# A change to a kernel

A Trainium2 kernel in raw Bass for eight cores. Each change is traced through the code before it is run; then its result is given, and at the end why.

## The kernel

This version passes the check below. Parts that the changes do not touch are left out, as marked.

~~~python
import numpy as np
import concourse.bass as bass
import concourse.mybir as mybir
from concourse.bass_utils import run_bass_kernel_spmd
F32 = mybir.dt.float32
BF16 = mybir.dt.bfloat16
F16 = mybir.dt.float16
F8 = mybir.dt.float8e4
I8 = mybir.dt.int8
AF = mybir.ActivationFunctionType
ALU = mybir.AluOpType
AXX = mybir.AxisListType.X
NB, L, D, S = 2, 8192, 1024, 16
# ... lines 14 to 17 left out
KD = D // 128
# ... lines 19 to 23 left out
NT = 17
# ... lines 25 to 27 left out
NCK = 16
CPAST, NC = 48, 65
RV = 18
TC = 410
NTC = 5
NOWN = NTC
RUNS = [None] * NOWN + [(4 * i, 4 * i + 4) for i in range(12)]
NRUN = len(RUNS)
ROWT = TLOC + 127
NQ = 129
NZ = 8
GROUPS = [(mi, n) for n in range(NTC) for mi in range(3)] + [(mi, n) for mi in range(3, NZ) for n in range(NTC)]
GROUP_OF = {g: i for i, g in enumerate(GROUPS)}
LAST = [max(i for i, g in enumerate(GROUPS) if g[0] == mi) for mi in range(NZ)]
NITEM = NTC * KD
# ... lines 43 to 64 stand in the diff
TILES = [3, 4, 4, 3, 2]
FIRST = [0, 3, 7, 11, 14]
COLS = [128 * n for n in TILES]
PASS_OF = [p for p in range(NPASS) for _ in range(TILES[p])]
# ... lines 69 to 78 left out
class Signal:
# ... lines 80 to 84 left out
    def up(self, *key, by=1):
        self.n += by
        self.found[key] = self.n
        self.found["end"] = self.n
        return self.sem, by
    def dma(self, *key):
        return self.up(*key, by=16)
    def at(self, *key):
        return self.sem, self.known.get(key, 1)
    def last(self):
        return self.sem, self.n
    def end(self):
        return self.sem, self.known.get("end", 1)
def build_program():
    _, known = write_program({})
    nc, _ = write_program(known)
    return nc
def write_program(known):
    nc = bass.Bass("TRN2", target_bir_lowering=False)
    signals = {}
    def sig(name):
        if name not in signals:
            signals[name] = Signal(nc, name, known)
        return signals[name]
# ... lines 109 to 112 left out
    d_xr = DT("x_rev_t", [128, KD * NC * 128])
    d_wnat = DT("w_in_x", [128, KD * D])
# ... lines 115 to 156 left out
    def at(name, shape, dt_, size):
        addr = place[0]
        place[0] = (addr + size + 31) // 32 * 32
        return nc.alloc_sbuf_tensor_at(name, shape, dt_, offset=addr)
    base = place[0]
    sb_rawt = at("f_rawt", [128, 2 * 512], F32, 4096)
    sb_u = at("f_u", [128, S * NC], F32, S * NC * 4)
    sb_dbc = at("f_dbc", [128, D], F32, D * 4)
    rows_at, stat_at = nc.lookup_mloc(sb_rawt).addr, nc.lookup_mloc(sb_dbc).addr
    sb_rowt = nc.alloc_sbuf_tensor_at("f_rowt", [128, ROWT], F32, offset=rows_at)
    assert rows_at + ROWT * 4 <= stat_at + 512
# ... lines 168 to 173 stand in the diff
    sb_first = at("f_first", [128, 128], F32, 512)
    sb_sh1 = at("f_sh1", [128, 128], F32, 512)
    sb_sel = at("f_sel", [128, RV], F32, RV * 4)
    sb_i01 = at("f_i01", [128, NQ], F32, NQ * 4)
    sb_pcol = at("f_pcol", [128, 1], F32, 4)
    sb_zc = at("f_zc", [128, NC], F32, NC * 4)
# ... lines 180 to 185 left out
    sb_la = at("f_la", [128, 128], F32, 512)
# ... lines 187 to 190 left out
    sb_raw = at("f_raw", [128, NC * RV], F32, NC * RV * 4)
    sb_col = at("f_col", [128, 12 * NC], F32, 12 * NC * 4)
    keep = place[0]
    sb_xh = at("f_xh", [128, KD * XR], BF16, KD * XR * 2)
# ... lines 195 to 200 stand in the diff
    zone_b = place[0]
    sb_xr = at("f_xr", [128, 2 * KD * 512], F32, 2 * KD * 512 * 4)
    sb_h = over("f_h", [128, S * 512], F32, zone_b)
    zone_a = place[0]
    sb_sq = at("f_sq", [128, KD * 512], F32, KD * 512 * 4)
    sb_pk = over("f_pk", [128, 2 * 2048], F32, zone_a)
    zone3 = place[0]
    sb_xt = at("f_xt", [128, 2 * KD * TC], F32, 2 * KD * TC * 4)
# ... lines 209 to 218 left out
    sb_q2 = at("f_q", [128, 8 * NQ], F32, 8 * NQ * 4)
# ... lines 220 to 286 left out
    ps = [psum[:, i * 512:(i + 1) * 512] for i in range(8)]
    psq = ps[6].bitcast(F16)
    ident, cwb, colw = sb_id.ap(), sb_cw.ap(), sb_colw.ap()
    wxh, wxl = sb_wxh.ap(), sb_wxl.ap()
    la, a128, dt, c12, mg, raw = sb_la.ap(), sb_a128.ap(), sb_dt.ap(), sb_c12.ap(), sb_mg.ap(), sb_raw.ap()
# ... lines 292 to 298 left out
    def capd(dram_ap, off, dims):
        return bass.AP(dram_ap.tensor, off, dims)
    def caps(h, off, dims):
        return bass.AP(h.ap().tensor, off, dims)
# ... lines 303 to 311 left out
    def u_sc(c0, c1):
        return caps(sb_u, c0, [[S * NC, 128], [NC, S], [1, c1 - c0]])
    def c_over_s(h, width, off, n):
        return caps(h, off, [[width, 128], [0, S], [1, n]])
    def s_over_c(h, width, off, n):
        return caps(h, off, [[width, 128], [1, S], [0, n]])
# ... lines 318 to 343 stand in the diff
    WRLD, WS_V, WS_A = [sig("wraw_loaded0"), sig("wraw_loaded1")], sig("wsplit_vector"), sig("wsplit_scalar")
    WR2LD = [sig(f"wraw2_loaded{k}") for k in range(3)]
    WM_V = sig("wscaled_vector")
    WI_T, WI_A, XZ = sig("win_tensor"), sig("win_scalar"), [sig(f"xz_stored{k}") for k in range(3)]
    LAB, P_A, G_T, G_V = [sig("logat_bc0"), sig("logat_bc1")], sig("p_scalar"), sig("g_tensor"), sig("g_vector")
    AM_T, AM_V, AMST, TOLD = sig("am_tensor"), sig("am_vector"), sig("am_stored"), sig("toep_loaded")
    Q_A, Q_T, XM_T, XM_V = sig("q_scalar"), sig("q_tensor"), sig("xmean_tensor"), sig("xmean_vector")
    XMST, XMLD, SH_T, SH_V = sig("xmean_stored"), sig("xmean_loaded"), sig("shift_tensor"), sig("shift_vector")
# ... lines 352 to 356 left out
    PKLD = [sig("wabs_loaded0"), sig("wabs_loaded1")]
# ... lines 358 to 363 left out
    QW_T, QW_V, QW_A = sig("wquant_tensor"), sig("wquant_vector"), sig("wquant_scalar")
# ... lines 365 to 428 left out
    def hs_tile(i, half):
        h, step, width = ((sb_ha, 512, 16 * 512), (sb_hx, XR // 2, 16 * XR // 2))[half]
# ... lines 431 to 448 left out
    def sync(e):
        for t, d in ((sb_vec, d_vec), (sb_la, d_alog)):
# ... lines 451 to 464 stand in the diff
        e.dma_start(out=s_am[:, 0:128], in_=d_zpad).then_inc(*AMST.dma())
        e.wait_ge(*SU_V.at("lat"))
        for dc in range(KD):
# ... lines 468 to 475 stand in the diff
                    s_wr(e, j)
            e.wait_ge(*WI_A.at("out", i))
            e.dma_start(out=capd(s_sz, mi * 128 * TLOC + n * TC, [[TLOC, 128], [1, TC]]),
                        in_=sb_o.ap()[:, (i % 3) * TC:(i % 3) * TC + TC]).then_inc(*XZ[i % 3].dma(i))
            if i + 1 in AT_P:
                for s in AT_P[i + 1]:
                    if s == 0:
                        e.wait_ge(*LATST.end())
                        e.wait_ge(*XN_V.end())
# ... lines 485 to 544 left out
        for t in range(16):
# ... lines 546 to 552 left out
            if t in (1, 5, 9):
                p = (t + 3) // 4
                e.wait_ge(*F_T.at("mm", p, KH - 1))
                if p == 1:
                    e.wait_ge(*XQST[0].at(6))
                    e.wait_ge(*LN_A.at("xq", 16))
                    e.dma_start(out=capd(s_xq, 6 * 128 * KD * WU + 128, [[KD * WU, 128], [WU, KD], [1, 2]]),
                                in_=caps(sb_xq16, 0, [[2 * KD, 128], [2, KD], [1, 2]])).then_inc(*XQST[1].dma(7))
                    e.wait_ge(*XQST[1].at(7))
                s_xqld(e, p + 1)
        for t in range(14, 16):
            e.wait_ge(*H_V.at("out", t))
            e.dma_start(out=capd(d_out, t * 128 * D, [[D, 128], [1, D]]),
                        in_=sb_x2t.ap()[:, (t % 2) * D:(t % 2) * D + D]).then_inc(*OUT[t % 2].dma(t))
        e.wait_ge(*OUT[0].end())
        e.wait_ge(*OUT[1].end())
# ... lines 569 to 577 stand in the diff
    def wr_of(j):
        return sb_wr2.ap() if wr_slot(j) == 2 else sb_wr.ap()[:, wr_slot(j) * D:wr_slot(j) * D + D]
    def wr_loaded(j):
        return (WRLD if j < 8 else WR2LD)[wr_slot(j)].at(j)
    def s_wr(e, j):
        if j > 1:
            e.wait_ge(*WS_V.at(j - 2))
        e.dma_start(out=wr_of(j), in_=d_win[8 + j]).then_inc(*WRLD[j % 2].dma(j))
# ... lines 586 to 605 left out
    def s_xqld(e, p):
        c, n = 0, width(p)
        while c < n:
            v, o = divmod(128 * FIRST[p] + 2 - 384 + c, WU)
            m = min(WU - o, n - c)
            e.dma_start(out=caps(sb_xq, c, [[KD * WX, 128], [WX, KD], [1, m]]),
                        in_=capd(s_xq, v * 128 * KD * WU + o, [[KD * WU, 128], [WU, KD], [1, m]])).then_inc(*XQLD[p % 2].dma(p))
            c += m
    def tensor(e):
        e.wait_ge(*VECLD.end())
        e.wait_ge(*SU_V.at("dt"))
        e.matmul(ps[7][:, 0:8], ones_bc, dt[:, 0:8], start=True, stop=True).then_inc(*SU_T.up("dtsum"))
        t_sums(e)
# ... lines 619 to 634 stand in the diff
                     start=True, stop=True).then_inc(*SU_T.up("m"))
        e.wait_ge(*SU_V.at("mg"))
        t_run(e, 0)
        t_ab(e, 0)
# ... lines 639 to 644 stand in the diff
            if mi == 0:
                e.wait_ge(*XN_V.at("lo", n, 1))
            if i > 2:
                e.wait_ge(*WI_A.at("out", i - 3))
            for pi in range(3):
# ... lines 650 to 670 stand in the diff
                e.wait_ge(*RN_V.end())
# ... lines 672 to 674 left out
            if i in AT_G:
                for s in AT_G[i]:
# ... lines 677 to 683 stand in the diff
            if i == AT_WSUM:
                t_wsum(e, 1)
            if i == AT_TOEP:
# ... lines 687 to 739 left out
        for half in range(2):
# ... lines 741 to 795 left out
            e.wait_ge(*GT_V.at("lo", tile_item(t)))
# ... lines 797 to 805 left out
    def t_wsum(e, wi):
        e.wait_ge(*QW_V.at("sum", wi))
        e.matmul(ps[5][:, 498 + wi:499 + wi], ones_bc, colw[:, wi:wi + 1], start=True, stop=True).then_inc(*QW_T.up("sum", wi))
    def qbank(s):
# ... lines 810 to 821 stand in the diff
        for k in range(KD):
            g = k % 4
            e.wait_ge(*RN_A.at("sq", v, k // 4))
            e.matmul(run_bank(v)[32 * g:32 * g + 32, 0:n], sb_sq1.ap(), sb_sq.ap()[:, k * 512:k * 512 + n],
                     start=False, stop=k > 3, tile_position=(0, 32 * g)).then_inc(*RN_T.up("sq", v, k // 4))
# ... lines 827 to 830 left out
    def t_run(e, v):
# ... lines 832 to 861 stand in the diff
        for jc in range(KD):
            e.matmul(ps[5][:, 416:432], col_bc(vc("bc", jc)), sb_m.ap()[:, jc * 16:jc * 16 + 16], start=jc == 0,
                     stop=False).then_inc(*SH_T.up())
        for ic in range(KD):
            e.matmul(ps[5][:, 416:432], col_bc(vc("binx", ic)), sb_wbt.ap()[:, ic * 32:ic * 32 + 16], start=False,
                     stop=ic == KD - 1).then_inc(*SH_T.up("c12"))
    def t_shift(e):
        e.wait_ge(*CO_V.at("past"))
        for f in range(2):
            for j, (mat, c0) in enumerate(((sb_sh1.ap(), CPAST), (col_first(), CPAST - 1))):
                e.matmul(ps[5][:, 310 + f * NT:310 + (f + 1) * NT], mat, cc((R1, TM)[f], c0, c0 + NT),
                         start=j == 0, stop=j == 1).then_inc(*SH_T.up("xc"))
# ... lines 874 to 880 stand in the diff
    def t_ab(e, n):
        e.wait_ge(*SC_G.at(n))
        if n:
            e.wait_ge(*AB_A.at(n - 1))
        for f in range(2):
            for i, c, j, m in PIECES:
                o = f * 4 * NTC + n * 4 + i
                e.matmul(ps[6 + f][:, c:c + m], col_bc(sb_cab.ap()[:, o:o + 1]), ident[:, j:j + m],
                         start=True, stop=True).then_inc(*AB_T.up(n))
    def t_g(e, s):
# ... lines 891 to 896 left out
        for dc in range(KD):
            e.matmul(ps[6 + s % 2][:, dc * 64:dc * 64 + 64], sb_p.ap()[:, (s % 2) * D + dc * 128:(s % 2) * D + dc * 128 + 128],
                     caps(sb_u, s * NC, [[S * NC, 128], [1, 64]]), start=True, stop=True).then_inc(*G_T.up(s))
    def t_q(e, q, h):
# ... lines 901 to 903 left out
        for d4 in range(4):
            dc = h * 4 + d4
# ... lines 906 to 912 stand in the diff
                         tile_position=(0, 32 * g)).then_inc(*Q_T.up(n))
# ... lines 914 to 922 left out
        last = FIRST[p] + TILES[p]
# ... lines 924 to 992 left out
    def vector(e):
# ... lines 994 to 1014 left out
            e.tensor_scalar(sl, sl, dt[:, 8 + dc:9 + dc], None, op0=ALU.mult).then_inc(*SU_V.up("la"))
# ... lines 1016 to 1024 left out
        e.tensor_copy(sb_lat.ap(), ps[6][:, 0:128]).then_inc(*SU_V.up("lat"))
        e.wait_ge(*SU_T.at("mt"))
        for jh in range(2):
            e.tensor_copy(sb_mt.ap()[:, jh * 512:jh * 512 + 512], ps[3 + jh]).then_inc(*SU_V.up("mt", jh))
        e.wait_ge(*SU_T.at("m"))
        e.wait_ge(*RN_T.at("ones", 0))
        for jc in range(KD):
            e.tensor_scalar(mg[:, jc * 32:jc * 32 + 16], ps[5][:, jc * RV:jc * RV + 16], dt[:, 16:17], vc("gc", jc),
                            op0=ALU.mult, op1=ALU.mult).then_inc(*SU_V.up())
        e.wait_ge(*SU_V.last())
        e.tensor_copy(caps(sb_mgz, 0, [[KD * 32, 128], [32, KD], [1, 16]]), caps(sb_mg, 0, [[KD * 32, 128], [32, KD], [1, 16]])
                      ).then_inc(*SU_V.up("mg"))
# ... lines 1037 to 1084 stand in the diff
            if i == AT_COLS:
                e.wait_ge(*CONST.end())
                e.wait_ge(*SELLD.end())
                v_cols(e, 0, NC, "past")
# ... lines 1089 to 1091 left out
            if i == AT_DBC:
                e.tensor_tensor(sb_dsb.ap(), vc("dsk", 0, KD), vc("binx", 0, KD), op=ALU.mult).then_inc(*DB_V.up())
                e.wait_ge(*DB_T.end())
                for k in range(2):
                    e.tensor_copy(sb_dbc.ap()[:, k * 512:k * 512 + 512], ps[3 + k]).then_inc(*DB_V.up("row"))
# ... lines 1097 to 1102 stand in the diff
            if i == AT_WCT + 4:
                v_wcstack(e)
            if i == AT_WSUM:
                v_wsum(e, 1)
                v_wscales(e, 1)
            if i == AT_TOEP:
                e.wait_ge(*XM_T.end())
                for q in range(4):
                    e.tensor_copy(sb_xmt.ap()[:, q * NQ:q * NQ + NQ], qbank(q * 4)[:, 0:NQ]).then_inc(*XM_V.up())
                v_bout(e)
            if i == AT_TOEP + 2:
# ... lines 1114 to 1203 left out
    def v_wcstack(e):
        s, x = sb_wcs.ap(), sb_wc32.ap()
        e.wait_ge(*RN_V.end())
# ... lines 1207 to 1213 left out
    def v_xmstack(e):
        s, x = sb_xms.ap(), sb_xm32.ap()
        e.wait_ge(*XMLD.end())
# ... lines 1217 to 1229 stand in the diff
    def v_wscales(e, wi):
        e.wait_ge(*QW_T.at("sum", wi))
        si, sw = wscale(2 * wi - 2), wscale(2 * wi - 1)
        e.tensor_scalar(si, ps[5][:, 498 + wi:499 + wi], 1.0 / (DH * D), 1e-5, op0=ALU.mult, op1=ALU.max
                        ).then_inc(*QW_V.up())
        e.wait_ge(*QW_V.last())
        e.reciprocal(sw, si).then_inc(*QW_V.up("scale", wi))
        e.wait_ge(*QW_V.last())
# ... lines 1238 to 1247 left out
    def v_rawt(e, v, key="rawt"):
        n = run_x(v)[3]
        e.wait_ge(*(RN_T.at("x", 0) if v == 0 and key == "rawt" else RN_T.at("sq", v, 1)))
        if v == 0 and key == "rawt":
            e.wait_ge(*SC_T.at(0))
# ... lines 1253 to 1279 stand in the diff
        e.tensor_tensor(c(VAR), c(MU), c(MU), op=ALU.mult).then_inc(*CO_V.up())
        e.wait_ge(*CO_V.last())
        e.tensor_tensor(c(VAR), c(E2), c(VAR), op=ALU.subtract).then_inc(*CO_V.up())
        e.wait_ge(*CO_V.last())
        e.tensor_scalar(c(V1), c(VAR), EPS, None, op0=ALU.add).then_inc(*CO_V.up())
        e.wait_ge(*CO_V.last())
        e.reciprocal(c(V1), c(V1)).then_inc(*CO_V.up("i1", key))
# ... lines 1287 to 1289 left out
        e.tensor_scalar(c(V2), c(VAR2), EPS, None, op0=ALU.add).then_inc(*CO_V.up())
        e.wait_ge(*CO_V.last())
        e.reciprocal(c(V2), c(V2)).then_inc(*CO_V.up("i2", key))
        e.wait_ge(*CO_A.at(key))
# ... lines 1294 to 1296 left out
        e.scalar_tensor_tensor(c(CB), c(MU), -1.0, c(CA), op0=ALU.mult, op1=ALU.mult).then_inc(*CO_V.up(key))
    def v_u(e):
        e.wait_ge(*CO_V.last())
# ... lines 1300 to 1306 stand in the diff
        e.tensor_tensor(r, c_over_s(sb_col, 12 * NC, CBZ * NC, NC), s_over_c(sb_c12, 32, 0, NC), op=ALU.mult
                        ).then_inc(*CO_V.up())
        e.wait_ge(*CO_V.last())
        e.tensor_tensor(u, u, r, op=ALU.add).then_inc(*CO_V.up())
        e.wait_ge(*CO_V.last())
        e.tensor_tensor(r, c_over_s(sb_zc, NC, 0, NC), s_over_c(sb_c12, 32, 16, NC), op=ALU.mult).then_inc(*CO_V.up())
        e.wait_ge(*CO_V.last())
        e.tensor_tensor(u, u, r, op=ALU.add).then_inc(*CO_V.up("u"))
    def v_wlo(e, j):
        e.wait_ge(*WS_A.at(j))
        e.tensor_tensor(split_of(j, 1), wr3(j), split_of(j, 0), op=ALU.subtract).then_inc(*WS_V.up(j))
    def wr3(j):
        return wr_of(j).rearrange("p (k m) -> p k m", k=KD)
    def split_of(j, part):
        if j < 8:
            return caps((sb_xh, sb_xl)[part], (j % 3) * 128, [[KD * XR, 128], [XR, KD], [1, 128]])
# ... lines 1323 to 1330 stand in the diff
        e.wait_ge(*AB_A.at(n))
        for k in range(4 * hh, 4 * hh + 4):
            x = x_of(n, k)
            e.scalar_tensor_tensor(x, x, vc("gc", k), ab_of(n, 0), op0=ALU.mult, op1=ALU.mult).then_inc(*XN_V.up())
            e.wait_ge(*XN_V.last())
            e.scalar_tensor_tensor(x, ab_of(n, 1), vc("gc", k), x, op0=ALU.mult, op1=ALU.add).then_inc(*XN_V.up("xk", n, k))
        XN_V.found[("x", n, hh)] = XN_V.n
    def v_normlo(e, n, hh):
        for k in range(4 * hh, 4 * hh + 4):
            e.wait_ge(*XN_A.at(n, k))
            e.scalar_tensor_tensor(xs(1, k, n * TC, TC), x_of(n, k), vc("bc", k), xs(0, k, n * TC, TC),
                                   op0=ALU.add, op1=ALU.subtract).then_inc(*XN_V.up("lo", n, hh))
# ... lines 1343 to 1352 left out
    def pk_of(c):
        return sb_pk.ap()[:, (c % 2) * 2048:(c % 2) * 2048 + 2048]
# ... lines 1355 to 1374 left out
        e.tensor_tensor(y_unit(1, q), y_slot(q), y_unit(0, q), op=ALU.subtract).then_inc(*GT_V.up("lo", q))
# ... lines 1376 to 1446 left out
        for half in range(2):
# ... lines 1448 to 1465 left out
        for half in range(2):
# ... lines 1467 to 1470 left out
    def v_ffn2_out(e, t):
# ... lines 1472 to 1475 left out
        e.scalar_tensor_tensor(x, pair(b), rs, x, op0=ALU.mult, op1=ALU.add).then_inc(*H_V.up("stt", t))
        H_V.found[("out", t)] = H_V.n
    def scalar(e):
        e.wait_ge(*VECLD.end())
        e.activation(dt[:, 0:8], vc("ldt", 0, 8), AF.Exp).then_inc(*SU_A.up("dt"))
        e.activation(la, la, AF.Exp).then_inc(*SU_A.up("ea"))
        a_sq(e, 0)
        e.wait_ge(*SU_V.at("la"))
        e.activation(la, la, AF.Exp).then_inc(*SU_A.up("abar"))
        e.wait_ge(*SU_V.at("clip"))
        e.activation(la, la, AF.Ln).then_inc(*SU_A.up("ln"))
# ... lines 1487 to 1503 stand in the diff
                e.wait_ge(*XZ[i % 3].at(i - 3))
            e.activation(sb_o.ap()[:, (i % 3) * TC:(i % 3) * TC + TC], ps[i % 3][:, 0:TC], AF.Silu, bias=vc("binz", mi)
                         ).then_inc(*WI_A.up("out", i))
# ... lines 1507 to 1521 stand in the diff
            if i in AT_P:
                for s in AT_P[i]:
                    e.wait_ge(*LAB[s % 2].at(s))
                    if s > 1:
# ... lines 1526 to 1545 stand in the diff
            a_gatehi(e, q)
            if q < NCC:
                a_wsign(e, q)
            if q in ITEM_SPLIT:
                a_whi(e, ITEM_SPLIT[q])
# ... lines 1551 to 1614 left out
    def a_quant(e, t):
# ... lines 1616 to 1619 left out
        e.activation(sb_q.ap()[0:h, (t % 3) * D:(t % 3) * D + D], sb_cc.ap()[0:h, :], AF.Copy, scale=sc(KK, t)[0:h, :],
                     bias=HALF16).then_inc(*LN_A.up("q", t))
    def a_wabs(e, wi, c, ck, col):
# ... lines 1623 to 1635 stand in the diff
        e.activation(cc(R1, c0, c1), cc(V1, c0, c1), AF.Sqrt).then_inc(*CO_A.up())
        e.wait_ge(*CO_V.at("i2", key))
        e.activation(cc(V2, c0, c1), cc(V2, c0, c1), AF.Sqrt).then_inc(*CO_A.up(key))
    def a_whi(e, j):
        e.wait_ge(*wr_loaded(j))
        if 2 < j < 8:
            e.wait_ge(*WI_T.at(LAST[j - 3]))
# ... lines 1643 to 1648 stand in the diff
        e.activation(split_of(j, 0), wr3(j), AF.Copy).then_inc(*WS_A.up(j))
    def a_ab(e, n):
        e.wait_ge(*AB_T.at(n))
        if n > 1:
            e.wait_ge(*XN_V.at("x", n - 2, 1))
        for f in range(2):
            e.activation(ab_of(n, f), ps[6 + f][:, 0:TC], AF.Copy).then_inc(*AB_A.up(n))
    def a_xn(e, n, hh):
        for k in range(4 * hh, 4 * hh + 4):
            e.wait_ge(*XN_V.at("xk", n, k))
            e.activation(xs(0, k, n * TC, TC), x_of(n, k), AF.Identity, bias=vc("bc", k)).then_inc(*XN_A.up(n, k))
# ... lines 1660 to 1751 left out
    def a_ffn2(e, t):
        x = sb_x2t.ap()[:, (t % 2) * D:(t % 2) * D + D]
        e.wait_ge(*H_G.at("nb", t))
        e.wait_ge(*X2LD[t % 2].at(t))
# ... lines 1756 to 1779 stand in the diff
                e.wait_ge(*WS_V.at(7))
            elif j == 10:
# ... lines 1782 to 1784 left out
            e.dma_start(out=wr_of(j), in_=d_win[j - 8] if j < 16 else d_wout[:, (j - 16) * D:(j - 15) * D]
                        ).then_inc(*WR2LD[wr_slot(j)].dma(j))
# ... lines 1787 to 1833 left out
        for p in range(2, NPASS):
# ... lines 1835 to 1840 left out
            g_ffn2(e, AT_END[p])
# ... lines 1842 to 1854 stand in the diff
        e.wait_ge(*SC_G.last())
        e.tensor_tensor(var, nm, nm, op=ALU.mult).then_inc(*SC_G.up())
        e.wait_ge(*SC_G.last())
        e.tensor_tensor(var, stat(1), var, op=ALU.subtract).then_inc(*SC_G.up())
        e.wait_ge(*SC_G.last())
        e.tensor_scalar(r1, var, EPS, None, op0=ALU.add).then_inc(*SC_G.up())
        e.wait_ge(*SC_G.last())
        e.tensor_tensor(r1, r1, root, op=ALU.pow).then_inc(*SC_G.up())
        e.wait_ge(*SC_G.last())
        e.tensor_tensor(t, var, r1, op=ALU.mult).then_inc(*SC_G.up())
        e.wait_ge(*SC_G.last())
        e.tensor_tensor(t, t, r1, op=ALU.mult).then_inc(*SC_G.up())
        e.wait_ge(*SC_G.last())
        e.tensor_scalar(t, t, EPS, None, op0=ALU.add).then_inc(*SC_G.up())
        e.wait_ge(*SC_G.last())
        e.tensor_tensor(t, t, root, op=ALU.pow).then_inc(*SC_G.up())
        e.wait_ge(*SC_G.last())
        e.tensor_tensor(ca, r1, t, op=ALU.mult).then_inc(*SC_G.up())
        e.wait_ge(*SC_G.last())
        e.tensor_tensor(cb, nm, ca, op=ALU.mult).then_inc(*SC_G.up(n))
# ... lines 1875 to 1891 left out
    def g_ln(e, t, which):
        h = tile_rows(t)
        f, key = ((RS4, "m0"), (KK, "m1"))[which]
# ... lines 1895 to 1945 left out
def host_inputs(inputs):
# ... lines 1947 to 1980 left out
    for core in range(8):
# ... lines 1982 to 1984 left out
        lo = max(t0 - 1, 0)
# ... lines 1986 to 2011 left out
~~~

## The check

Each version is built for the chip and then run in the instruction-level simulator with its race detector on. The run must end, and the outputs must be finite and agree with the reference within bounds. A version can fail by a data race, a semaphore race, a deadlock, NaN or inf, wrong values, a read of memory that it has not written, or a refusal by the build. The simulator fills memory that was never written with NaN and refuses most reads of bytes that still belong to an earlier tile.

## Change 1, to the kernel above

~~~diff
--- before.py
+++ after.py
@@ -43,22 +43,35 @@
 WU = 256
 XR = 2560
 XROW = 2 * XR
-RUN_AT = (5, 6, 7, 8, 9, 9, 10, 11, 12, 13, 13, 14)
-SQ_AT = (4, 5, 6, 7, 8, 9, 9, 10, 11, 12, 13, 13)
-def those(places, i):
-    return [NOWN + p for p, at in enumerate(places) if at == i]
-AT_SHIFT = 20
-AT_COLS = 16
-AT_DBC = 17
-AT_P = {18 + j: (2 * j, 2 * j + 1) for j in range(8)}
-AT_G = {19 + j: (2 * j, 2 * j + 1) for j in range(8)}
-AT_AM = 27
-AT_Q = {27 + j: (j // 2, j % 2) for j in range(8)}
-AT_QM = {28 + j: (j // 2, j % 2) for j in range(8)}
-AT_WCT = 17
-AT_TOEP = 36
-AT_ABS = {16 + c: c for c in range(NCK)}
-AT_WSUM = 32
+RUN_AT = {0: 6, 1: 3, 2: 7, 3: 4}
+RUN_AT.update({4 + j: 8 + j for j in range(9)})
+SQ_AT = {i - 1: v for i, v in RUN_AT.items() if i}
+CHUNK_AT = {i + 1: v for i, v in RUN_AT.items() if v >= NOWN}
+CHUNK_AT[0] = NOWN
+STAT_AT = {i + 1: v for i, v in RUN_AT.items() if v < NOWN}
+SEQ = [0, 1, 2, NOWN] + [RUN_AT[i] for i in sorted(RUN_AT)]
+POS = {v: i for i, v in enumerate(SEQ)}
+AB_AT = {0: 2, 3: 3, 6: 4}
+XN_AT = {1: (2, 0), 2: (2, 1), 4: (3, 0), 5: (3, 1), 7: (4, 0), 8: (4, 1)}
+NORM_AT = {0: (2, 0), 1: (2, 1), 3: (3, 0), 4: (3, 1), 6: (4, 0), 7: (4, 1)}
+LO_AT = {2: ((2, 0),), 3: ((2, 1),), 5: ((3, 0), (3, 1)), 8: ((4, 0), (4, 1))}
+AT_OWN, AT_TURN, AT_C12 = 6, 7, 8
+BANK5 = [("stat", 1), ("stat", 2), ("chunk", NOWN)]
+for i in range(1, 14):
+    BANK5.append(("chunk", CHUNK_AT[i]) if i in CHUNK_AT else ("stat", STAT_AT[i]))
+    BANK5 += [k for at, k in ((AT_OWN, ("own",)), (AT_TURN, ("turn",)), (AT_C12, ("c12",))) if at == i]
+AT_SHIFT = 18
+AT_COLS = 14
+AT_DBC = 15
+AT_P = {16 + j: (2 * j, 2 * j + 1) for j in range(8)}
+AT_G = {17 + j: (2 * j, 2 * j + 1) for j in range(8)}
+AT_AM = 25
+AT_Q = {25 + j: (j // 2, j % 2) for j in range(8)}
+AT_QM = {26 + j: (j // 2, j % 2) for j in range(8)}
+AT_WCT = 15
+AT_TOEP = 34
+AT_ABS = {14 + c: c for c in range(NCK)}
+AT_WSUM = 30
 SPLIT_AT = {32 + j: 8 + j for j in range(8)}
 ITEM_SPLIT = {2 + 2 * j: 16 + j for j in range(8)}
 NPASS = 5
@@ -168,6 +181,7 @@
     sb_mgz = nc.alloc_sbuf_tensor_at("f_mgz", [128, KD * 32], F32, offset=stat_at + 512)
     sb_st = nc.alloc_sbuf_tensor_at("f_st", [128, 8 * NTC], F32, offset=stat_at + 1536)
     sb_cab = nc.alloc_sbuf_tensor_at("f_cab", [128, 8 * NTC], F32, offset=stat_at + 1696)
+    sb_rawp = nc.alloc_sbuf_tensor_at("f_rawp", [128, 512], F32, offset=stat_at + 1920)
     sb_stt = nc.alloc_sbuf_tensor_at("f_stt", [128, 16], F32, offset=stat_at + 1856)
     small = place[0]
     sb_rev = at("f_rev", [128, 128], F32, 512)
@@ -195,6 +209,7 @@
     sb_xl = at("f_xl", [128, KD * XR], BF16, KD * XR * 2)
     def over(name, shape, dt_, addr):
         return nc.alloc_sbuf_tensor_at(name, shape, dt_, offset=addr)
+    sb_xu = over("f_xu", [128, KD * XR // 2], F32, keep)
     sb_nat = over("f_nat", [128, KD * D], F32, nc.lookup_mloc(sb_xl).addr)
     zone1 = place[0]
     sb_wr = at("f_wr", [128, 2 * D], F32, 2 * D * 4)
@@ -318,26 +333,27 @@
     PIECES = ((0, 0, 0, 128), (1, 128, 0, 128), (2, 256, 0, 128), (3, 384, 102, 26))
     def run_x(v):
         if v < NOWN:
-            h, o, w = ((sb_xt, 0, 2 * KD * TC), (sb_xr, 0, 2 * KD * 512), (sb_xr, KD * 512, 2 * KD * 512),
-                       (sb_xt, KD * TC, 2 * KD * TC), (sb_xt, 0, 2 * KD * TC))[v]
-            return h, o, w, TC
-        return sb_xr, ((v + 1) % 2) * KD * 512, 2 * KD * 512, 512
+            h, o, w, step = ((sb_xt, 0, 2 * KD * TC, TC), (sb_xt, KD * TC, 2 * KD * TC, TC),
+                             (sb_xu, 2 * TC, KD * XR // 2, XR // 2),
+                             (sb_xt, 0, 2 * KD * TC, TC), (sb_xt, KD * TC, 2 * KD * TC, TC))[v]
+            return h, o, w, TC, step
+        return sb_xr, ((v + 1) % 2) * KD * 512, 2 * KD * 512, 512, 512
     def run_bank(v):
-        return ps[3 + v % 2] if v else ps[0]
+        return ps[3 + POS[v] % 2] if v else ps[0]
     def rawt_of(v):
-        return sb_rowt.ap()[:, v * TC:v * TC + TC] if v < NOWN else sb_rawt.ap()[:, (v % 2) * 512:(v % 2) * 512 + 512]
+        return sb_rowt.ap()[:, v * TC:v * TC + TC] if v < NOWN else sb_rawp.ap()
     def run_loaded(v):
         return XTLD[v].end() if v < NOWN else XRLD[(v + 1) % 2].at(v)
     CONST, WCTLD = sig("const_loaded"), sig("wct_loaded")
     VECLD, SELLD = sig("vecs_loaded"), sig("sel_loaded")
-    SC_T, SC_V, SC_G = sig("stat_tensor"), sig("stat_vector"), sig("stat_gpsimd")
+    SC_T, SC_G, B5_V = sig("stat_tensor"), sig("stat_gpsimd"), sig("bank5_vector")
     DB_T, DB_V = sig("dskip_tensor"), sig("dskip_vector")
     ST_V = sig("stack_vector")
     NATLD = [sig(f"win_nat_loaded{k}") for k in range(KD)]
     SU_T, SU_V, SU_A, LATST = sig("setup_tensor"), sig("setup_vector"), sig("setup_scalar"), sig("logat_stored")
     XRLD = [sig("run_loaded0"), sig("run_loaded1")]
     RN_T, RN_V, RN_A = sig("run_tensor"), sig("run_vector"), sig("run_scalar")
-    CH_T, CH_V = sig("chunk_tensor"), sig("chunk_vector")
+    CH_T, Q_V = sig("chunk_tensor"), sig("q_vector")
     CO_V, CO_A = sig("cols_vector"), sig("cols_scalar")
     AB_T, AB_A = sig("abc_tensor"), sig("abc_scalar")
     XTLD, XN_V, XN_A = [sig(f"xt_loaded{k}") for k in range(NTC)], sig("norm_vector"), sig("norm_scalar")
@@ -451,14 +467,12 @@
             e.dma_start(out=t.ap(), in_=d).then_inc(*VECLD.dma())
         for t, d in ((sb_wbt, d_wbt), (sb_sel, d_sel), (sb_id, d_id)):
             e.dma_start(out=t.ap(), in_=d).then_inc(*SELLD.dma())
-        for ic in range(KD):
-            e.dma_start(out=sb_nat.ap()[:, ic * D:(ic + 1) * D], in_=d_wnat[:, ic * D:(ic + 1) * D]
-                        ).then_inc(*NATLD[ic].dma())
+        for ic in range(4):
+            s_nat(e, ic)
         s_xt(e, 1)
         for j in range(2):
             s_wr(e, j)
-        for n in range(2, 4):
-            s_xt(e, n)
+        s_xt(e, 2)
         for t, d in ((sb_rev, d_rev), (sb_sh1, d_sh1), (sb_i01, d_i01), (sb_pcol, d_pcol), (sb_zc, d_zc), (sb_cw, d_cw),
                      (sb_hcol, d_hcol)):
             e.dma_start(out=t.ap(), in_=d).then_inc(*CONST.dma())
@@ -468,8 +482,9 @@
             e.dma_start(out=capd(s_logat, dc * 128, [[D, S], [1, 128]]), in_=sb_lat.ap()[dc * 16:(dc + 1) * 16, :]
                         ).then_inc(*LATST.dma())
         s_wr(e, 2)
-        e.wait_ge(*XN_V.at("lo", 0, 1))
-        s_xt(e, 4)
+        for n in range(3, NTC):
+            e.wait_ge(*XN_V.at("lo", n - 3, 1))
+            s_xt(e, n)
         for i, (mi, n) in enumerate(GROUPS):
             for j in range(3, NZ):
                 if LAST[j - 3] == i:
@@ -569,9 +584,12 @@
     def w1s_load(e, j):
         e.dma_start(out=caps(sb_w1s, (j % 2) * 8 * 2048 + 1536, [[16 * 2048, 128], [2048, KD], [1, 512]]),
                     in_=capd(s_wq, j * 512, [[NCK * 2048, 128], [DH, KD], [1, 512]])).then_inc(*W1SLD[j % 2].dma(j))
+    def s_nat(e, ic):
+        e.dma_start(out=sb_nat.ap()[:, ic * D:(ic + 1) * D], in_=d_wnat[:, ic * D:(ic + 1) * D]
+                    ).then_inc(*NATLD[ic].dma())
     def s_xt(e, n):
-        h, o, w, _ = run_x(n)
-        e.dma_start(out=caps(h, o, [[w, 128], [TC, KD], [1, TC]]),
+        h, o, w, _, step = run_x(n)
+        e.dma_start(out=caps(h, o, [[w, 128], [step, KD], [1, TC]]),
                     in_=capd(d_xt, n * TC, [[KD * TLOC, 128], [TLOC, KD], [1, TC]])).then_inc(*XTLD[n].dma())
     def wr_slot(j):
         return j % 2 if j < 8 else (j - 8) % 3
@@ -619,16 +637,15 @@
         e.wait_ge(*SELLD.end())
         e.wait_ge(*SU_A.at("ln"))
         e.transpose(ps[6][:, 0:128], la, ident).then_inc(*SU_T.up("la"))
+        t_stat(e, 0)
         for ic in range(KD):
-            if ic == 6:
-                t_stat(e, 0)
             e.wait_ge(*NATLD[ic].end())
             g = ic % 4
             for jh in range(2):
                 e.matmul(ps[3 + jh][32 * g:32 * g + 32, :], sb_wbt.ap()[:, ic * 32:ic * 32 + 32],
                          sb_nat.ap()[:, ic * D + jh * 512:ic * D + jh * 512 + 512], start=ic < 4, stop=ic > 3,
                          tile_position=(0, 32 * g)).then_inc(*SU_T.up("mt"))
-        e.wait_ge(*SC_V.at(0))
+        e.wait_ge(*B5_V.at("stat", 0))
         for jc in range(KD):
             e.wait_ge(*SU_V.at("mt", jc // 4))
             e.matmul(ps[5][:, jc * RV:jc * RV + RV], sb_mt.ap()[:, jc * 128:jc * 128 + 128], sb_sel.ap(),
@@ -639,6 +656,7 @@
         for v in range(1, 3):
             t_run(e, v)
             t_stat(e, v)
+        t_run(e, NOWN)
         t_ab(e, 1)
         for i, (mi, n) in enumerate(GROUPS):
             e.wait_ge(*WS_V.at(mi))
@@ -650,21 +668,20 @@
                 for k in range(KD):
                     e.matmul(ps[i % 3][:, 0:TC], wz(pi == 1, mi % 3, k), xs(pi == 2, k, n * TC, TC),
                              start=pi == 0 and k == 0, stop=pi == 2 and k == KD - 1).then_inc(*WI_T.up(i))
-            if i in (0, 3, 6):
-                t_ab(e, 2 + i // 3)
-            if i in (0, 2):
-                t_run(e, 3 + i // 2)
-            if i in (1, 3):
-                t_stat(e, 3 + i // 2)
-            if i == 4:
+            if i in AB_AT:
+                t_ab(e, AB_AT[i])
+            if i in CHUNK_AT:
+                t_chunks(e, CHUNK_AT[i])
+            if i in RUN_AT:
+                t_run(e, RUN_AT[i])
+            if i in STAT_AT:
+                t_stat(e, STAT_AT[i])
+            if i == AT_OWN:
                 t_own(e)
-            if i == 5:
+            if i == AT_TURN:
                 t_turn(e)
+            if i == AT_C12:
                 t_c12(e)
-            for v in those(RUN_AT, i):
-                t_run(e, v)
-            for v in those(RUN_AT, i - 1):
-                t_chunks(e, v)
             if i == AT_SHIFT:
                 t_shift(e)
             if i == AT_DBC:
@@ -677,7 +694,7 @@
                     t_g(e, s)
             if i == AT_AM:
                 e.wait_ge(*P_A.end())
-                e.wait_ge(*CH_V.end())
+                e.wait_ge(*B5_V.at("chunk", NRUN - 1))
                 e.transpose(ps[5][0:16, 0:128], sb_pss.ap(), ident).then_inc(*AM_T.up())
             if i in AT_QM:
                 t_q(e, *AT_QM[i])
@@ -810,12 +827,14 @@
         return ps[(3, 4, 6, 7)[s // 4]]
     def col_first():
         return sb_first.ap()
+    def bank5_free(*key):
+        return B5_V.at(*BANK5[BANK5.index(key) - 1])
     def t_xsum(e, v, w, out, stop, key):
-        h, o, width_, n = run_x(v)
+        h, o, width_, n, step = run_x(v)
         for k in range(KD):
             g = k % 4
             e.matmul(out[32 * g:32 * g + 32, 0:n], w[:, k * 32:k * 32 + 32],
-                     caps(h, o + k * n, [[width_, 128], [1, n]]), start=k < 4, stop=stop and k > 3,
+                     caps(h, o + k * step, [[width_, 128], [1, n]]), start=k < 4, stop=stop and k > 3,
                      tile_position=(0, 32 * g)).then_inc(*RN_T.up(key, v))
     def t_sqsum(e, v):
         n = run_x(v)[3]
@@ -832,30 +851,33 @@
         if v == 0:
             t_xsum(e, 0, sb_mgz.ap(), ps[2], True, "x")
             return
-        if v > 2:
-            e.wait_ge(*RN_V.at("rawt", v - 2))
+        if POS[v] > 2:
+            e.wait_ge(*RN_V.at("rawt", SEQ[POS[v] - 2]))
         e.wait_ge(*run_loaded(v))
         t_xsum(e, v, mg, run_bank(v), False, "x")
         t_sqsum(e, v)
     def t_stat(e, n):
         e.wait_ge(*(RN_V.at("rawt", n) if n else RN_V.at("sums")))
-        if n:
-            e.wait_ge(*(SC_V.at(n - 1) if n > 1 else SU_V.at("m")))
+        if n == 1:
+            e.wait_ge(*SU_V.at("m"))
+        elif n > 1:
+            e.wait_ge(*bank5_free("stat", n))
         for i, c, j, m in PIECES:
             e.matmul(ps[5][:, 8 * n + 2 * i:8 * n + 2 * i + 2], rawt_of(n)[:, c - j:c - j + 128], sb_sel.ap()[:, 16:18],
                      start=True, stop=True).then_inc(*SC_T.up(n))
     def t_own(e):
         e.wait_ge(*RN_V.at("rawt", NOWN - 1))
-        e.wait_ge(*SC_V.at(NOWN - 1))
+        e.wait_ge(*bank5_free("own"))
         for j in range(NT):
             e.matmul(ps[5][:, j * RV:j * RV + RV], sb_rowt.ap()[:, 1 + j * 128:129 + j * 128], sb_sel.ap(),
                      start=True, stop=True).then_inc(*CH_T.up("own"))
     def t_turn(e):
         e.wait_ge(*CONST.end())
-        e.wait_ge(*CH_V.at("own"))
+        e.wait_ge(*B5_V.at("own"))
+        e.wait_ge(*bank5_free("turn"))
         e.matmul(ps[5][:, 0:NT * RV], sb_rev.ap(), raw[:, CPAST * RV:NC * RV], start=True, stop=True).then_inc(*CH_T.up("turn"))
     def t_c12(e):
-        e.wait_ge(*CH_V.at("turn"))
+        e.wait_ge(*bank5_free("c12"))
         for jc in range(KD):
             e.matmul(ps[5][:, 400:416], ones_bc, mg[:, jc * 32:jc * 32 + 16], start=jc == 0, stop=jc == KD - 1
                      ).then_inc(*SH_T.up())
@@ -874,7 +896,7 @@
     def t_chunks(e, v):
         c0, c1 = RUNS[v]
         e.wait_ge(*RN_V.at("rawt", v))
-        e.wait_ge(*(CH_V.at(v - 1) if v > NOWN else SH_V.at("c12")))
+        e.wait_ge(*bank5_free("chunk", v))
         for j in range(c1 - c0):
             e.matmul(ps[5][:, j * RV:j * RV + RV], rawt_of(v)[:, j * 128:j * 128 + 128],
                      sb_sel.ap(), start=True, stop=True).then_inc(*CH_T.up(v))
@@ -906,7 +928,8 @@
             for g in range(4):
                 s = q * 4 + g
                 n = (q * 2 + h) * 16 + d4 * 4 + g
-                e.wait_ge(*Q_A.at(n))
+                if g == 0:
+                    e.wait_ge(*Q_A.at(n // 4))
                 e.matmul(qbank(s)[32 * g:32 * g + 17, 0:NQ],
                          caps(sb_h, s * 512 + dc * 64 + CPAST - 1, [[S * 512, 128], [1, 17]]),
                          sb_q2.ap()[:, (n % 8) * NQ:(n % 8) * NQ + NQ], start=dc == 0, stop=False,
@@ -1037,48 +1060,42 @@
         e.tensor_copy(caps(sb_m, 0, [[KD * 16, 128], [16, KD], [1, 16]]),
                       bass.AP(psum.tensor, 5 * 512, [[4096, 128], [RV, KD], [1, 16]])).then_inc(*SU_V.up("m"))
         v_rawt(e, 0)
-        for hh in range(2):
-            v_norm(e, 0, hh)
+        v_norm(e, 0, 0)
         v_rawt(e, 1)
+        v_norm(e, 0, 1)
         v_stat(e, 1)
-        for hh in range(2):
-            v_normlo(e, 0, hh)
+        v_normlo(e, 0, 0)
         v_rawt(e, 2)
+        v_normlo(e, 0, 1)
         v_stat(e, 2)
         v_wlo(e, 0)
+        v_rawt(e, NOWN)
+        v_norm(e, 1, 0)
         v_wlo(e, 1)
-        for hh in range(2):
-            v_norm(e, 1, hh)
+        v_norm(e, 1, 1)
+        v_wlo(e, 2)
         for hh in range(2):
             v_normlo(e, 1, hh)
-        v_wlo(e, 2)
         for i, (mi, n) in enumerate(GROUPS):
-            if i == 0:
-                v_rawt(e, 3)
-            if i in (0, 3, 6):
-                for hh in range(2):
-                    v_norm(e, 2 + i // 3, hh)
-                if i == 0:
-                    v_stat(e, 3)
-                for hh in range(2):
-                    v_normlo(e, 2 + i // 3, hh)
-            if i == 2:
-                v_rawt(e, 4)
-            if i == 3:
-                v_stat(e, 4)
-            if i in (4, 5):
-                v_own(e, ("own", "turn")[i - 4])
-            if i == 5:
-                e.wait_ge(*SH_T.at("c12"))
-                e.tensor_copy(c12[:, 0:16], ps[5][:, 400:416]).then_inc(*SH_V.up())
-                e.tensor_scalar(c12[:, 16:32], ps[5][:, 416:432], dt[:, 16:17], None, op0=ALU.mult).then_inc(*SH_V.up("c12"))
+            for n_, hh in LO_AT.get(i, ()):
+                v_normlo(e, n_, hh)
+            if i in STAT_AT:
+                v_stat(e, STAT_AT[i])
+            if i in RUN_AT:
+                v_rawt(e, RUN_AT[i])
+            if i in CHUNK_AT:
+                v_chunks(e, CHUNK_AT[i])
+            if i in (AT_OWN, AT_TURN):
+                v_own(e, "own" if i == AT_OWN else "turn")
+            if i in NORM_AT:
+                v_norm(e, *NORM_AT[i])
             for j in range(3, NZ):
                 if LAST[j - 3] == i:
                     v_wlo(e, j)
-            for v in those(RUN_AT, i):
-                v_rawt(e, v)
-            for v in those(RUN_AT, i - 1):
-                v_chunks(e, v)
+            if i == AT_C12:
+                e.wait_ge(*SH_T.at("c12"))
+                e.tensor_copy(c12[:, 0:16], ps[5][:, 400:416]).then_inc(*B5_V.up())
+                e.tensor_scalar(c12[:, 16:32], ps[5][:, 416:432], dt[:, 16:17], None, op0=ALU.mult).then_inc(*B5_V.up("c12"))
             if i == AT_SHIFT:
                 e.wait_ge(*SH_T.at("xc"))
                 e.tensor_copy(sb_xc.ap(), ps[5][:, 310:310 + 2 * NT]).then_inc(*SH_V.up())
@@ -1097,6 +1114,10 @@
             if i in AT_G:
                 for s in AT_G[i]:
                     v_scan(e, s)
+            if i in AT_ABS:
+                v_wabs(e, AT_ABS[i])
+            if i in AT_Q:
+                v_q(e, *AT_Q[i])
             if i == AT_AM:
                 e.wait_ge(*AM_T.end())
                 e.tensor_copy(sb_amt.ap(), ps[5][0:16, 0:128]).then_inc(*AM_V.up())
@@ -1217,13 +1238,27 @@
         e.tensor_copy(s, x).then_inc(*ST_V.up())
         e.wait_ge(*ST_V.last())
         e.tensor_tensor(s[64:80, :], x[64:80, :], s[64:80, :], op=ALU.subtract).then_inc(*ST_V.up("xm"))
+    def v_wabs(e, c):
+        e.wait_ge(*PKLD[c % 2].at(c))
+        e.tensor_reduce(colw[:, 16 + c:17 + c], pk_of(c), axis=AXX, op=ALU.add, apply_absolute_value=True
+                        ).then_inc(*QW_V.up("absc", c))
+    def q_cols(b, n=4):
+        return caps(sb_q2, (b % 2) * 4 * NQ, [[8 * NQ, 128], [NQ, n], [1, NQ]])
+    def v_q(e, q, h):
+        for d4 in range(4):
+            b = (q * 2 + h) * 4 + d4
+            k = (h * 4 + d4) * 16 + q * 4
+            if b > 1:
+                e.wait_ge(*Q_T.at(b * 4 - 5))
+            e.tensor_tensor(q_cols(b), caps(sb_i01, 0, [[NQ, 128], [0, 4], [1, NQ]]),
+                            caps(sb_la, k, [[128, 128], [1, 4], [0, NQ]]), op=ALU.mult).then_inc(*Q_V.up(b))
     def v_wmul(e, j):
         e.wait_ge(*wr_loaded(j))
         w = wr3(j)
         e.tensor_tensor(w, w, caps(sb_dbc, (j - 8) * 128, [[D, 128], [0, KD], [1, 128]]), op=ALU.mult
                         ).then_inc(*WM_V.up(j))
     def v_wsum(e, wi):
-        e.wait_ge(*QW_A.at("abs", wi))
+        e.wait_ge(*(QW_V.at("absc", NCK - 1) if wi == 1 else QW_A.at("abs", wi)))
         c0, c1 = ((16, 16 + NCK), (56, 56 + NCC))[wi - 1]
         e.tensor_reduce(colw[:, wi:wi + 1], colw[:, c0:c1], axis=AXX, op=ALU.add
                         ).then_inc(*QW_V.up("sum", wi))
@@ -1253,27 +1288,23 @@
             e.wait_ge(*RN_V.at("sums"))
             e.tensor_tensor(rawt_of(0), ps[2][:, 0:n], rawt_of(0), op=ALU.add).then_inc(*RN_V.up("rawt", 0))
             return
-        if v == NOWN:
-            e.wait_ge(*CH_T.at("own"))
-        elif v == NOWN + 1:
-            e.wait_ge(*CH_T.at("own"))
-        elif v > NOWN:
-            e.wait_ge(*CH_T.at(v - 2))
+        if v > NOWN:
+            e.wait_ge(*CH_T.at(v - 1))
         e.tensor_copy(rawt_of(v), run_bank(v)[:, 0:n]).then_inc(*(RN_V.up("rawt", v) if key == "rawt" else RN_V.up(key)))
     def v_stat(e, n):
         e.wait_ge(*SC_T.at(n))
-        e.tensor_copy(sb_st.ap()[:, 8 * n:8 * n + 8], ps[5][:, 8 * n:8 * n + 8]).then_inc(*SC_V.up(n))
+        e.tensor_copy(sb_st.ap()[:, 8 * n:8 * n + 8], ps[5][:, 8 * n:8 * n + 8]).then_inc(*B5_V.up("stat", n))
     def v_own(e, key):
         e.wait_ge(*CH_T.at(key))
-        e.tensor_copy(raw[:, CPAST * RV:NC * RV], ps[5][:, 0:NT * RV]).then_inc(*CH_V.up(key))
+        e.tensor_copy(raw[:, CPAST * RV:NC * RV], ps[5][:, 0:NT * RV]).then_inc(*B5_V.up(key))
     def v_chunks(e, v):
         c0, c1 = RUNS[v]
         e.wait_ge(*CH_T.at(v))
-        e.tensor_copy(raw[:, c0 * RV:c1 * RV], ps[5][:, 0:(c1 - c0) * RV]).then_inc(*CH_V.up(v))
+        e.tensor_copy(raw[:, c0 * RV:c1 * RV], ps[5][:, 0:(c1 - c0) * RV]).then_inc(*B5_V.up("chunk", v))
     def v_cols(e, c0, c1, key):
         def c(f):
             return cc(f, c0, c1)
-        e.wait_ge(*CH_V.last())
+        e.wait_ge(*B5_V.last())
         e.tensor_scalar(c(MU), rawv(16, c0, c1), 1.0, None, op0=ALU.mult).then_inc(*CO_V.up())
         e.tensor_scalar(c(E2), rawv(17, c0, c1), 1.0, None, op0=ALU.mult).then_inc(*CO_V.up())
         e.wait_ge(*CO_V.last())
@@ -1300,7 +1331,7 @@
         e.tensor_tensor(cc(CAZ, 0, NC), cc(CA, 0, NC), sb_zc.ap(), op=ALU.mult).then_inc(*CO_V.up())
         e.tensor_tensor(cc(CBZ, 0, NC), cc(CB, 0, NC), sb_zc.ap(), op=ALU.mult).then_inc(*CO_V.up())
         e.wait_ge(*CO_V.last())
-        e.wait_ge(*SH_V.at("c12"))
+        e.wait_ge(*B5_V.at("c12"))
         u, r = u_sc(0, NC), raw_sc(0, NC)
         e.tensor_tensor(u, r, c_over_s(sb_col, 12 * NC, CAZ * NC, NC), op=ALU.mult).then_inc(*CO_V.up())
         e.wait_ge(*CO_V.last())
@@ -1323,8 +1354,8 @@
         h = ((sb_wxh, sb_wxl) if j < 16 else (sb_woh, sb_wol))[part]
         return caps(h, (j % 8) * D, [[KD * D, 128], [128, KD], [1, 128]])
     def x_of(n, k):
-        h, o, w, _ = run_x(n)
-        return caps(h, o + k * TC, [[w, 128], [1, TC]])
+        h, o, w, _, step = run_x(n)
+        return caps(h, o + k * step, [[w, 128], [1, TC]])
     def ab_of(n, f):
         return sb_ab.ap()[:, (n % 2) * 2 * TC + f * TC:(n % 2) * 2 * TC + f * TC + TC]
     def v_norm(e, n, hh):
@@ -1487,17 +1518,18 @@
         e.wait_ge(*SU_A.last())
         e.activation(a128, la, AF.Exp, scale=128.0).then_inc(*SU_A.up("a128"))
         a_sq(e, 1)
-        a_whi(e, 0)
         a_ab(e, 0)
         a_xn(e, 0, 0)
         a_sq(e, 2)
+        a_whi(e, 0)
         a_xn(e, 0, 1)
+        a_sq(e, NOWN)
+        a_ab(e, 1)
         a_whi(e, 1)
-        a_ab(e, 1)
         a_xn(e, 1, 0)
         a_whi(e, 2)
+        a_sq(e, NOWN + 1)
         a_xn(e, 1, 1)
-        a_sq(e, 3)
         for i, (mi, n) in enumerate(GROUPS):
             e.wait_ge(*WI_T.at(i))
             if i > 2:
@@ -1507,15 +1539,12 @@
             for j in range(3, NZ):
                 if LAST[j - 3] == i:
                     a_whi(e, j)
-            if i in (0, 3, 6):
-                a_ab(e, 2 + i // 3)
-                a_xn(e, 2 + i // 3, 0)
-            if i in (1, 4, 7):
-                a_xn(e, 2 + i // 3, 1)
-            if i == 1:
-                a_sq(e, 4)
-            for v in those(SQ_AT, i):
-                a_sq(e, v)
+            if i in SQ_AT:
+                a_sq(e, SQ_AT[i])
+            if i in AB_AT:
+                a_ab(e, AB_AT[i])
+            if i in XN_AT:
+                a_xn(e, *XN_AT[i])
             if i == AT_COLS:
                 e.wait_ge(*CONST.end())
                 a_cols(e, 0, NC, "past")
@@ -1526,20 +1555,11 @@
                         e.wait_ge(*G_T.at(s - 2))
                     e.activation(sb_p.ap()[:, (s % 2) * D:(s % 2) * D + D], sb_lab.ap()[:, (s % 2) * D:(s % 2) * D + D], AF.Exp,
                                  scale=sb_pcol.ap(), accum_out=sb_pss.ap()[:, s:s + 1]).then_inc(*P_A.up(s))
-            if i in AT_ABS:
-                c = AT_ABS[i]
-                e.wait_ge(*PKLD[c % 2].at(c))
-                a_wabs(e, 1, c, pk_of(c), 16 + c)
             if i in AT_Q:
                 q, h = AT_Q[i]
-                for d4 in range(4):
-                    for g in range(4):
-                        k = (h * 4 + d4) * 16 + q * 4 + g
-                        n8 = (q * 2 + h) * 16 + d4 * 4 + g
-                        if n8 > 7:
-                            e.wait_ge(*Q_T.at(n8 - 8))
-                        e.activation(sb_q2.ap()[:, (n8 % 8) * NQ:(n8 % 8) * NQ + NQ], sb_i01.ap(), AF.Exp,
-                                     scale=la[:, k:k + 1]).then_inc(*Q_A.up(n8))
+                for b in range((q * 2 + h) * 4, (q * 2 + h) * 4 + 4):
+                    e.wait_ge(*Q_V.at(b))
+                    e.activation(q_cols(b), q_cols(b), AF.Exp).then_inc(*Q_A.up(b))
             if i in SPLIT_AT:
                 a_whi(e, SPLIT_AT[i])
         for q in range(NITEM):
@@ -1623,13 +1643,13 @@
         e.activation(ck, ck, AF.Abs, accum_out=colw[:, col:col + 1]).then_inc(*QW_A.up("absc", wi, c))
         QW_A.found[("abs", wi)] = QW_A.n
     def a_sq(e, v):
-        h, o, w, n = run_x(v)
+        h, o, w, n, step = run_x(v)
         e.wait_ge(*run_loaded(v))
         for half in range(2):
             if v:
-                e.wait_ge(*RN_T.at("sq", v - 1, half))
+                e.wait_ge(*RN_T.at("sq", SEQ[POS[v] - 1], half))
             e.activation(caps(sb_sq, half * 4 * 512, [[KD * 512, 128], [512, 4], [1, n]]),
-                         caps(h, o + half * 4 * n, [[w, 128], [n, 4], [1, n]]), AF.Square
+                         caps(h, o + half * 4 * step, [[w, 128], [step, 4], [1, n]]), AF.Square
                          ).then_inc(*RN_A.up("sq", v, half))
     def a_cols(e, c0, c1, key):
         e.wait_ge(*CO_V.at("i1", key))
@@ -1643,6 +1663,7 @@
         elif 7 < j < 16:
             if j == 8:
                 e.wait_ge(*G_T.end())
+                e.wait_ge(*QW_V.at("absc", NCK - 1))
             e.wait_ge(*WM_V.at(j))
         elif j == 16:
             e.wait_ge(*Q_T.end())
@@ -1756,24 +1777,25 @@
         e.activation(x, x, AF.Identity, bias=hcolumn(t, 1)).then_inc(*H_A.up("x", t))
     def gpsimd(e):
         s_xt(e, 0)
-        for n in range(4):
+        for ic in range(4, KD):
+            s_nat(e, ic)
+        g_stat(e, 0)
+        for v in range(NOWN, NOWN + 2):
+            g_run(e, v)
+        for n in range(1, 3):
             g_stat(e, n)
-        for v in range(NOWN, NRUN):
-            c0, c1 = RUNS[v]
-            if v < NOWN + 2:
-                e.wait_ge(*XN_V.at("lo", v - NOWN + 1, 1))
-            else:
-                e.wait_ge(*RN_T.at("sq", v - 2, 1))
-            if v == NOWN + 1:
+        for v in range(NOWN + 2, NRUN):
+            if v == NOWN + 4:
+                g_stat(e, 3)
+            if v == NOWN + 5:
                 g_stat(e, 4)
-            e.dma_start(out=caps(sb_xr, ((v + 1) % 2) * KD * 512, [[2 * KD * 512, 128], [512, KD], [1, 512]]),
-                        in_=capd(d_xr, c0 * 128, [[KD * NC * 128, 128], [NC * 128, KD], [1, 512]])
-                        ).then_inc(*XRLD[(v + 1) % 2].dma(v))
+            e.wait_ge(*RN_T.at("sq", v - 2, 1))
+            g_run(e, v)
         for c in range(NCK):
             if c < 2:
                 e.wait_ge(*RN_T.end())
             else:
-                e.wait_ge(*QW_A.at("absc", 1, c - 2))
+                e.wait_ge(*QW_V.at("absc", c - 2))
             e.dma_start(out=pk_of(c), in_=d_w1[:, c * 2048:c * 2048 + 2048]).then_inc(*PKLD[c % 2].dma(c))
         for j in range(8, 24):
             if j < 10:
@@ -1842,13 +1864,17 @@
             g_ffn2(e, AT_EDGE[p])
         for t in range(FIRST[NPASS - 1], 16):
             g_ffn2(e, t)
+    def g_run(e, v):
+        e.dma_start(out=caps(sb_xr, ((v + 1) % 2) * KD * 512, [[2 * KD * 512, 128], [512, KD], [1, 512]]),
+                    in_=capd(d_xr, RUNS[v][0] * 128, [[KD * NC * 128, 128], [NC * 128, KD], [1, 512]])
+                    ).then_inc(*XRLD[(v + 1) % 2].dma(v))
     def g_stat(e, n):
         def stat(i):
             return caps(sb_st, 8 * n + i, [[8 * NTC, 128], [2, 4]])
         var, r1, t, nm = (sb_stt.ap()[:, 4 * i:4 * i + 4] for i in range(4))
         ca, cb = (sb_cab.ap()[:, f * 4 * NTC + 4 * n:f * 4 * NTC + 4 * n + 4] for f in range(2))
         root = caps(sb_cst, 1, [[2, 128], [0, 4]])
-        e.wait_ge(*SC_V.at(n))
+        e.wait_ge(*B5_V.at("stat", n))
         if n:
             e.wait_ge(*SC_G.last())
         e.tensor_scalar(nm, stat(0), -1.0, None, op0=ALU.mult).then_inc(*SC_G.up())
~~~

### Trace

1. Hunks in order.
 - Schedule tables: `RUN_AT`, `SQ_AT`, `CHUNK_AT`, `STAT_AT`, `SEQ`, `POS`, `BANK5` replace the tuples. The later places move two items earlier: `AT_Q` starts at 25, `AT_QM` at 26, `AT_WSUM` is 30, `AT_TOEP` is 34.
 - SBUF: `sb_rawp` at `stat_at + 1920`; `sb_xu` laid over `sb_xh`.
 - `run_x` gains a step; `run_bank` goes by `POS`; `rawt_of` uses one buffer.
 - Signals: `B5_V` replaces `SC_V` and `CH_V`; `Q_V` is new.
 - Sync: fewer `NATLD` loads; tiles 3 and 4 wait for `lo` of tiles 0 and 1.
 - Tensor: bank 5 ordered by `bank5_free`; one `Q_A` wait per four matmuls.
 - Vector: runs, stats and chunks are reordered; `v_wabs` and `v_q` are new.
 - Scalar: `a_sq` order changes; the Abs pass leaves; Exp is batched in place.
 - GpSimd: takes half of the `NATLD` loads, uses `g_run`, and waits for `QW_V` "absc" before reloading `pk`.

2. Does `sb_rawp` touch its neighbours? `sb_stt` occupies 1856 to 1920 from `stat_at`; `sb_rawp` occupies 1920 to 3968, inside the 4096 bytes of `sb_dbc`. The `sb_dbc` row copy comes at item 15, and the last chunk run (16) is read by `t_chunks` at item 13. `v_chunks(16)` has waited for that before vector item 15. No overlap in time.

3. Is the single `rawp` overwritten early? Run 6 (vector item 0) waits `CH_T.at(5)`, run 7 (item 2) waits `CH_T.at(6)` from tensor item 1, and run 16 (item 12) waits `CH_T.at(15)`, also from tensor item 12, where `t_chunks(15)` precedes `t_run(16)`. `e.wait_ge(*CH_T.at(v - 1))` closes it.

4. Is bank 5 handed over in order? `BANK5` begins stat 1, stat 2, chunk 5, then chunk 6 (i=1), stat 3, chunk 7, stat 4, chunk 8, chunk 9, own, chunk 10, turn, chunk 11, c12 and so on. Chunk 5 is copied at vector item 0, before chunk 6 in item 1. At item 6 the tensor queue issues `t_chunks(9)`, `t_run(10)`, `t_own`; vector issues `v_rawt(10)`, `v_chunks(9)`, `v_own`. `v_rawt(10)` needs only `CH_T(9)` and run 10's sums, both issued before `t_own`, so no cycle forms there. Each user waits for the preceding copy.

5. Does `sb_xu` collide with the split activations? Tile 2 starts at fp32 column 820 of a 1280-column row, thus bf16 columns 1640 to 2460 of each `xh` row. The weight splits use columns 0 to 383. The definition of `xs` is left out, so exact columns are not formed. The later `xh` tiles 3 and 4 are written by `a_xn` from item 4. It waits for `XN_V` "xk" of tile 3, issued by `v_norm(3, 0)` in vector item 3 after `v_normlo(2, 1)` in that item. `LO_AT` is walked before `NORM_AT`, so tile 2 has been read by then.

6. The Abs reduction: `AT_ABS` covers items 14 to 29, chunks 0 to 15. GpSimd loads the first two after `RN_T.end()`, reached at tensor item 12, and reloads after `QW_V.at("absc", c - 2)`. Vector item 14 thus waits for something already on its way. `v_wsum(1)` at item 30 waits `QW_V.at("absc", NCK - 1)`, from item 29. The sources are on vector's own queue and complete earlier.

7. Now `v_q`. It writes four columns into half `b % 2` of `sb_q2` and, for b > 1, waits `Q_T.at(b * 4 - 5)`. Batch b-2 has matmuls n = 4b-8 to 4b-5, so the reuse guard names the right matmul. Operands are fp32 in SBUF. Tensor waits `Q_A.at(n // 4)` at g == 0, and Scalar waits `Q_V.at(b)`. Data ordering is sound.

8. Which tensor item releases each batch? One call covers four batches with only two halves, so its third batch must wait for its own first batch to be consumed. First trip: vector item 25, (0,0), b = 0..3; b = 2 waits n = 3, issued by `t_q(0,0)` at tensor item 26. Can tensor reach item 26 while vector stands in item 25? Tensor item 25 has the AM transpose, waiting on `P_A` and a past `B5_V`. Item 26 waits `WS_V.at(5)`, made at vector item 14 (`LAST[2]` = 14), and `WI_A` out 23. Scalar at item 25 serves b = 0 before blocking on b = 2. This trip can proceed.

9. Does any item in 25 to 32 make tensor wait for vector work placed after `v_q`? `AT_WSUM` is 30. Vector's order in item 30 is `if i in AT_Q: v_q(...)`, then later `if i == AT_WSUM: v_wsum(e, 1)`. Tensor in item 30 runs `t_q(*AT_QM[30])`, which is j = 4, then `t_wsum(e, 1)`, whose first line is `e.wait_ge(*QW_V.at("sum", wi))`.
 - Vector item 30 is j = 5, (q,h) = (2,1), b = 20 to 23.
 - b = 20 waits n = 75 and b = 21 waits n = 79, both j = 4, issued in tensor item 30 before `t_wsum`. They pass.
 - b = 22 waits n = 83: group 80..95 is j = 5, d4 = 0, g = 3. `AT_QM` places j = 5 at item 31.
 - Tensor cannot reach item 31, since `t_wsum(e, 1)` in item 30 waits for "sum" 1.
 - "sum" 1 is incremented only in `v_wsum(e, 1)`, behind b = 22 on vector.
 The cycle is closed.

10. Might something else release it? `Q_T` at key 83 counts tensor increments up to that matmul, and tensor is stopped before it. `QW_V` "sum" 1 carries the count after vector's sixteen "absc" increments; no other printed increment stands in for it. Program order on each queue is fixed. Formerly Scalar held the `Q_T` wait and Vector was free to run `v_wsum`, so that cycle was absent; moving the guard to Vector creates it.

11. Remaining places: `g_run(5)` and `g_run(6)` fill separate halves, and run 7 onwards waits `RN_T.at("sq", v - 2, 1)`; `s_xt(3)` and `s_xt(4)` wait for the low splits of tiles 0 and 1, which used the same `sb_xt` halves. `a_sq` follows `SEQ`, and its pre-loop and `SQ_AT` trips cover runs 0 to 16 in that order. Nothing earlier is found in the printed lines.

12. Weighing: the buffer moves and bank 5 hand-over close. The certain fault is the item 30 cycle: Vector in `v_q` at b = 22 waits for tensor item 31, while Tensor in item 30 waits for `v_wsum` behind it. It holds on every schedule, so a deadlock is forecast.

Verdict before the run: it deadlocks (chance of passing: 4 in 100).

### Result

The version deadlocked.

~~~text
DeadlockException: Deadlock detected!
simulate(): machine quiescent with 5 timeline(s) still parked — deadlock:
  Core 0: DVE waits for PE, PE waits for DVE.
  Core 0: DVE is stuck at I-8039 (EventSemaphore, just before kernel.py:1253): q_tensor (Sem163) is 80 and must be >= 84. PE I-2417 (Matmult, kernel.py:933) would add 1, but comes 29 instructions after I-2388, where PE is stuck; 47 more instructions would add to it.
  Core 0: PE is stuck at I-2388 (EventSemaphore, just before kernel.py:825): wquant_vector (Sem215) is 16 and must be >= 17. DVE I-8044 (TensorReduce, kernel.py:1263) would add 1, but comes 5 instructions after I-8039, where DVE is stuck; 37 more instructions would add to it.
  Core 0: SP is stuck at I-293 (EventSemaphore, just before kernel.py:493): win_scalar (Sem149) is 31 and must be >= 32. ACT I-11370 (Activation, kernel.py:1537) would add 1, but comes 6 instructions after I-11364, where ACT is stuck; 8 more instructions would add to it.
  Core 0: ACT is stuck at I-11364 (EventSemaphore, just before kernel.py:1562): q_vector (Sem128) is 22 and must be >= 23. DVE I-8040 (TensorTensor, kernel.py:1253) would add 1, but comes 1 instruction after I-8039, where DVE is stuck; 9 more instructions would add to it.
  Core 0: PL is stuck at I-13510 (EventSemaphore, just before kernel.py:1807): wsplit_vector (Sem142) is 8 and must be >= 9. DVE I-8069 (TensorTensor, kernel.py:1348) would add 1, but comes 30 instructions after I-8039, where DVE is stuck; 15 more instructions would add to it.
~~~

## Trying a fix

Step 9 found it: DVE's q_tensor wait for 84 is batch 22's guard on matmul 83, and PE's wquant_vector wait for 17 is "sum" 1. `v_wsum(e, 1)` must precede `v_q` in vector item 30; that keeps the change's places, including `AT_WSUM = 30`.

~~~diff
--- before.py
+++ after.py
@@ -1117,4 +1117,7 @@
             if i in AT_ABS:
                 v_wabs(e, AT_ABS[i])
+            if i == AT_WSUM:
+                v_wsum(e, 1)
+                v_wscales(e, 1)
             if i in AT_Q:
                 v_q(e, *AT_Q[i])
@@ -1124,7 +1127,4 @@
             if i == AT_WCT + 4:
                 v_wcstack(e)
-            if i == AT_WSUM:
-                v_wsum(e, 1)
-                v_wscales(e, 1)
             if i == AT_TOEP:
                 e.wait_ge(*XM_T.end())
~~~

All sixteen "absc" counts exist after item 29, and `v_wscales` waits only for `t_wsum`, behind matmuls 64 to 79, whose batches Vector finished in item 29. Batch 22 then finds Tensor free to reach item 31. Counts on `QW_V` keep their order and no space moves. The main risk is a fault hidden behind this one in later items, where left-out lines may still expect Scalar's former Abs pass. A pass is the likelier end. Chance of passing: 80 in 100.

The patched version passed the check.

The passing run confirms that the item 30 cycle is gone; the patched version was not run on a chip. The patch cures it and keeps every place of the change. The try's "must precede `v_q`" is too strict: by the printed waits, `v_wsum(e, 1)` need only stand ahead of batch 22, and `v_wscales` could have stayed behind `v_q`. As patched, batches 20 and 21 also stand behind `v_wscales`. The forecast's "waits only for `t_wsum`" is false: `v_wscales` also has `e.wait_ge(*QW_V.last())`, twice in the printed lines, for Vector's own earlier increments.

## Why change 1 failed

Each queue runs in program order, so a wait also holds back everything behind it; if that includes what the awaited engine needs first, neither moves. This follows from the code's waits.

In the earlier kernel ScalarE held the `Q_T` waits. Vector's `v_wsum(e, 1)`, in item 32, waited for ScalarE's "abs", whose last pass (item 31) stood ahead of that item's `Q_T` waits. The `Q_T` waits of item 30 needed no matmul later than tensor's item 31, ahead of `t_wsum` in item 32.

A chip would hang too: engines have separate instruction streams joined only by semaphores, and the Trainium skill's page "Debugging Trainium Hangs" lists an unsatisfiable set of waits as a cause of hangs.

The trace in hindsight. The forecast was right, and by the true cause; steps 8 and 9 decided it, and their places and keys hold. Step 10 is too strong in "Vector was free to run `v_wsum`": the earlier `v_wsum(e, 1)` waited for ScalarE's "abs", and only the `Q_T` wait was absent from vector's queue.

Step 5 left the columns of `xs` open, since its definition is left out. The patched version leaves that overlay unchanged and passed, so the simulator raised nothing there. The `rawp`, bank 5 and `pk` hand-overs of steps 2, 3, 4 and 6 also stand unchanged in it.

To carry over. When a wait moves to another engine's queue, list what that engine issues after it, in the same item and in later ones, and check that the engine being waited for needs none of it, directly or through a third engine, before it makes the awaited increment.
